# A change to a kernel

A Trainium2 kernel in raw Bass. Each change is traced through the code before it is run; then its result is given, and at the end why.

## The inputs

The reference program's inputs, by name, type and shape:

~~~text
x: float32 [16, 256, 256]
cond_1024: float32 [16, 256]
L0_cond_Wm: float32 [256, 1536]
L0_cond_bm: float32 [1536]
L0_cond_Lam_re: float32 [64]
L0_cond_Lam_im: float32 [64]
L0_cond_B_re: float32 [64, 256]
L0_cond_B_im: float32 [64, 256]
L0_cond_C_re: float32 [256, 64]
L0_cond_C_im: float32 [256, 64]
L0_cond_D_diag: float32 [256]
L0_cond_log_step: float32 [64]
L0_cond_Wc: float32 [256, 512]
L0_cond_bc: float32 [512]
L0_cond_W1: float32 [256, 1024]
L0_cond_b1: float32 [1024]
L0_cond_W2: float32 [1024, 256]
L0_cond_b2: float32 [256]
~~~

## The kernel

This version passes the check below. Parts that the changes do not touch are left out, as marked.

~~~python
from contextlib import ExitStack
import concourse.bass as bass
from concourse import mybir
F32 = mybir.dt.float32
F32R = mybir.dt.float32r
ALU = mybir.AluOpType
ACT = mybir.ActivationFunctionType
LN_EPS = 1e-5
P = 128
TWO_PI_A = 6.28125
TWO_PI_B = 0.0019350051879882812
TWO_PI_C = 3.019916050561733e-07
INV_TWO_PI = 0.15915494309189535
TWO_PI_BELOW = 6.283185005187988
ROUND_TO_1 = 12582912.0
ROUND_TO_256TH = 49152.0
E_BASE = 2.7182817459106445
E_REST = 3.0367860004432146e-08
def cond_seq_kernel(nc, x, t, Wm, bm, Lam_re, Lam_im, B_re, B_im, C_re, C_im, D_diag, log_step,
                    Wc, bc, W1, b1, W2, b2, out):
    NB, L, D = x.shape
    S = Lam_re.shape[0]
    F = W1.shape[1]
    SEQ = 2
    GT = SEQ * L
    NG = NB // SEQ
    NT = GT // P
    TS = L // P
    ND = D // P
    NF = F // P
    NM = Wm.shape[1] // P
    NCC = Wc.shape[1] // P
    HS = 4
    assert 2 * S == P and GT == 512 and NG >= 6
    with ExitStack() as ctx:
        def sb(name, shape, dt=F32):
            return ctx.enter_context(nc.sbuf_tensor(name, shape, dt))
        def sem(name):
            return ctx.enter_context(nc.semaphore(name))
        ps_h = ctx.enter_context(nc.psum_tensor("ps_h", [P, 2, GT], F32))
        ps_ff = ctx.enter_context(nc.psum_tensor("ps_ff", [P, ND, GT], F32))
        ps_p = ctx.enter_context(nc.psum_tensor("ps_p", [P, SEQ, GT], F32))
        ps_q = ctx.enter_context(nc.psum_tensor("ps_q", [P, SEQ, GT], F32))
        ident = sb("ident", [P, P])
        steps = sb("steps", [P, L])
        sign = sb("sign", [P, 1])
        twice_sign = sb("twice_sign", [P, 1])
        ln_eps = sb("ln_eps", [P, NT])
        minus_half = sb("minus_half", [P, NT])
        e_base = sb("e_base", [P, 1])
        c_rows = sb("c_rows", [P, ND, P])
        b_first = sb("b_first", [P, D])
        b_second = sb("b_second", [P, D])
        w1 = sb("w1", [P, ND, F])
        w1h, w1l = sb("w1h", [P, ND, F], F32R), sb("w1l", [P, ND, F], F32R)
        w2h, w2l = sb("w2h", [P, NF, D], F32R), sb("w2l", [P, NF, D], F32R)
        wm = sb("wm", [P, ND, NM * P])
        wc = sb("wc", [P, ND, NCC * P])
        NV1, NV2 = 3 + NM, NCC + ND + ND + NF
        vec_rows1, vec_rows2 = sb("vec_rows1", [NV1, P]), sb("vec_rows2", [NV2, P])
        vecs = sb("vecs", [P, NV1 + NV2])
# ... lines 62 to 68 left out
        shift_v = sb("shift_v", [P, ND, NB])
        gate_b2 = sb("gate_b2", [P, ND, NB])
        sc = sb("sc", [P, 32])
        turn_f = sb("turn_f", [P, L])
        turn_c = sb("turn_c", [P, L])
        turns = sb("turns", [P, 2, L])
        turns_w = sb("turns_w", [P, 2, L])
        turns_r = sb("turns_r", [P, 2, L])
        cos_t = sb("cos_t", [P, L])
        sin_raw = sb("sin_raw", [P, L])
        sin_t = sb("sin_t", [P, L])
        decay = sb("decay", [P, L])
        b_bar = sb("b_bar", [P, D])
        b_tmp = sb("b_tmp", [P, D])
        bT = sb("bT", [P, ND, P])
        bTh, bTl = sb("bTh", [P, ND, P], F32R), sb("bTl", [P, ND, P], F32R)
        cT = sb("cT", [P, ND, P])
        cTh, cTl = sb("cTh", [P, ND, P], F32R), sb("cTl", [P, ND, P], F32R)
        carried = [sb(f"carried{n}", [P, 1]) for n in range(2)]
# ... lines 88 to 114 left out
        x_loaded = [sem("x0_loaded"), sem("x1_loaded"), sem("x2_loaded"), sem("x_rest_loaded")]
# ... lines 116 to 120 left out
        wm_loaded = sem("wm_loaded")
# ... lines 122 to 124 left out
        pool_consts = sem("pool_consts")
        vec_consts = sem("vec_consts")
        own_step = sem("own_step")
        vecs_turned = sem("vecs_turned")
        vecs_made = sem("vecs_made")
        dt_raised = sem("dt_raised")
        re_dt_made = sem("re_dt_made")
        mag_raised = sem("mag_raised")
        turns_made = sem("turns_made")
        trig_made = sem("trig_made")
        mod_a_summed = sem("mod_a_summed")
        gate_a_summed = sem("gate_a_summed")
        gate_a_made = sem("gate_a_made")
        mod_a_made = sem("mod_a_made")
        b_bar_made = sem("b_bar_made")
        b_turned = sem("b_turned")
        b_high = sem("b_high")
        b_low = sem("b_low")
        c_turned = sem("c_turned")
        c_high = sem("c_high")
        c_low = sem("c_low")
        mod_summed = sem("mod_summed")
        mod_made = sem("mod_made")
        vecs2_made = sem("vecs2_made")
# ... lines 149 to 191 left out
        HIGH, LOW = slice(0, S), slice(S, P)
        V_LAM_RE, V_LAM_IM, V_LOG_STEP, V_BM = range(4)
        V_BC = NV1
        V_DD, V_B2, V_B1 = range(V_BC + NCC, V_BC + NCC + 3 * ND, ND)
        vec = lambda r: vecs[:, r:r + 1]
        SHIFT_A, SCALE_A, GATE_A, SHIFT_F, SCALE_F, GATE_F = range(0, NM, ND)
        SCALE_C, SHIFT_C = range(NM, NM + NCC, ND)
        NA = 2 * ND
        N_VEC_LOADS, N_BC_LOADS = 5, 2 + 4
        POOL_CONSTS, VEC_CONSTS = 3, 7
        def seq(tile, n):
            return tile[..., n * L:(n + 1) * L]
        def bank(ps, n, d):
            return ps[:, n, d * L:(d + 1) * L]
        def at_batch(table, ct, g, n):
            return table[:, ct, bass.ds(g * SEQ + n, 1)]
        def rows(g):
            return xs[:, bass.ds(g, 1)].rearrange("p g n d -> p (g n) d")
        def run(eng, fill, tick, last):
            fill()
            with eng.Fori(3, NG - 1) as k:
                tick(k)
            for k in range(NG - 1, last + 1):
                tick(k)
        def has(k, lag):
            return not isinstance(k, int) or 0 <= k - lag < NG
        block = ctx.enter_context(nc.Block())
        @block.sync
        def _(sp):
            def load_vec(rows_tile, r, a, done):
                a = a.rearrange("(r p) -> r p", p=P)
                sp.dma_start(rows_tile[r:r + a.shape[0], :], a).then_inc(done, 16)
            sp.dma_start(xs[:, 0], x_rows[0]).then_inc(x_loaded[0], 16)
            for r, a in ((V_LAM_RE, Lam_re), (V_LAM_IM, Lam_im), (V_LOG_STEP, log_step)):
                sp.dma_start(vec_rows1[r:r + 1, :].rearrange("o (h s) -> o h s", s=S),
# ... lines 227 to 229 left out
            wm_cols = Wm.rearrange("(k p) n -> p k n", p=P)
            sp.dma_start(wm[:, :, 0:NA * P], wm_cols[:, :, 0:NA * P]).then_inc(wa_loaded, 16)
            for half, first, second in ((HIGH, B_re, B_im), (LOW, B_im, B_re)):
                sp.dma_start(b_first[half, :], first).then_inc(bc_loaded, 16)
                sp.dma_start(b_second[half, :], second).then_inc(bc_loaded, 16)
            sp.dma_start(wm[:, :, NA * P:2 * NA * P], wm_cols[:, :, NA * P:2 * NA * P]).then_inc(wb_loaded, 16)
            sp.dma_start(c_rows[:, :, 0:S], C_re.rearrange("(k p) s -> p k s", p=P)).then_inc(bc_loaded, 16)
            sp.dma_start(c_rows[:, :, S:P], C_im.rearrange("(k p) s -> p k s", p=P)).then_inc(bc_loaded, 16)
            for v_col, a in ((V_BC, bc), (V_DD, D_diag), (V_B2, b2), (V_B1, b1)):
                load_vec(vec_rows2, v_col - NV1, a, vecs2_loaded)
            sp.dma_start(wm[:, :, 2 * NA * P:], wm_cols[:, :, 2 * NA * P:]).then_inc(wm_loaded, 16)
            sp.dma_start(wc[:, :, :], Wc.rearrange("(k p) n -> p k n", p=P)).then_inc(wc_loaded, 16)
            sp.dma_start(xs[:, 1], x_rows[1]).then_inc(x_loaded[1], 16)
            sp.dma_start(w1[:, :, :], W1.rearrange("(k p) n -> p k n", p=P)).then_inc(w_loaded[0], 16)
            sp.dma_start(w2, W2.rearrange("(k p) n -> p k n", p=P)).then_inc(w_loaded[1], 16)
            for g in range(2, NG):
                sp.dma_start(xs[:, g], x_rows[g]).then_inc(x_loaded[min(g, 3)], 16)
            with sp.Fori(0, NG) as g:
                for n in range(2):
# ... lines 249 to 254 left out
        def _(pool):
            pool.iota(steps[:, :], [[1, L]], base=0, channel_multiplier=0,
                      allow_small_or_imprecise_dtypes=True).then_inc(pool_consts, 1)
            pool.wait_ge(pool_consts, 1)
            pool.memset(ident[:, :], 0.0).then_inc(pool_consts, 1)
            pool.wait_ge(pool_consts, 2)
            pool.affine_select(ident[:, :], ident[:, :], pattern=[[-1, P]], compare_op=ALU.not_equal,
                               fill=1.0, base=0, channel_multiplier=1).then_inc(pool_consts, 1)
            def rstd(i, count, tiles, stats_sem, mv, var, eps_sem, r, r_sem):
                pool.wait_ge(stats_sem, i * count + count)
                pool.tensor_tensor(var[:, tiles], mv[:, tiles, 1], ln_eps[:, tiles], ALU.add).then_inc(eps_sem, 1)
                pool.wait_ge(eps_sem, i + 1)
                pool.tensor_tensor(r[:, tiles], var[:, tiles], minus_half[:, tiles], ALU.pow).then_inc(r_sem, 1)
            def rstd_of_x(g):
                rstd(g, 2 * NT, slice(0, NT), stats_a_made, mv_a, var_a, var_a_eps, rstd_a, rstd_a_made)
            def rstd_of_y1(g):
                for n in range(SEQ):
                    rstd(g * SEQ + n, 2 * TS, slice(n * TS, (n + 1) * TS), stats_b_made, mv_b, var_b, var_b_eps,
                         rstd_b, rstd_b_made)
            def low_u(g, ns=range(SEQ)):
                for n in ns:
                    pool.wait_ge(u_high, g * SEQ + n + 1)
                    pool.tensor_tensor(seq(ul, n), seq(u, n), seq(uh, n).bitcast(F32), ALU.subtract).then_inc(u_low, 1)
            def low_weights(n):
                flat = [a[:, :, :].rearrange("p a b -> p (a b)") for a in ((w1, w1h, w1l), (h, w2h, w2l))[n]]
                for m in range(4):
                    full, high, low = (a[:, m * 512:(m + 1) * 512] for a in flat)
                    pool.wait_ge(w_high, 4 * n + m + 1)
                    pool.tensor_tensor(low, full, high.bitcast(F32), ALU.subtract).then_inc(w_low, 1)
            def low_h(c, f):
                i = c * NF + f
                pool.wait_ge(h_high, i + 1)
                if not (isinstance(c, int) and i < HS):
                    pool.wait_ge(f2_done, i + 1 - HS)
                pool.tensor_tensor(hl[:, f % HS, :], h[:, f % HS, :], hh[:, f % HS, :].bitcast(F32),
                                   ALU.subtract).then_inc(h_low, 1)
            def fill():
                pool.wait_ge(vec_consts, VEC_CONSTS)
                rstd_of_x(0)
                pool.wait_ge(vecs_made, 2)
                pool.tensor_tensor(sc[:, 0:1], e_base[:, :], vec(V_LOG_STEP), ALU.pow).then_inc(dt_raised, 1)
                pool.wait_ge(re_dt_made, 1)
                pool.tensor_tensor(sc[:, 4:5], e_base[:, :], sc[:, 3:4], ALU.pow).then_inc(mag_raised, 1)
                low_u(0, [0])
                pool.wait_ge(b_high, 2)
                pool.tensor_tensor(bTl[:, :, :], bT[:, :, :], bTh[:, :, :].bitcast(F32), ALU.subtract).then_inc(b_low, 1)
                low_u(0, [1])
                pool.wait_ge(c_high, 2)
                pool.tensor_tensor(cTl[:, :, :], cT[:, :, :], cTh[:, :, :].bitcast(F32), ALU.subtract).then_inc(c_low, 1)
                rstd_of_x(1)
                low_weights(0)
                rstd_of_y1(0)
                low_u(1)
                low_weights(1)
                low_h(0, 0)
                low_h(0, 1)
                rstd_of_x(2)
                low_h(0, 2)
                low_h(0, 3)
                low_u(2)
                low_h(0, 4)
                rstd_of_y1(1)
                low_h(0, 5)
                low_h(0, 6)
                low_h(0, 7)
# ... lines 320 to 336 left out
        def _(dve):
            n_steps = [0]
            def step(ins):
                n_steps[0] += 1
                ins.then_inc(own_step, 1)
            def own():
                dve.wait_ge(own_step, n_steps[0])
            def carry(scratch):
                dve.tensor_copy(scratch[:, :], sign[:, :])
            def norm_stats(i, count, group_tiles, tiles, stats, mv, done):
                for n in tiles:
                    dve.bn_stats(stats[:, n, :], group_tiles[:, n, :]).then_inc(done, 1)
                dve.wait_ge(done, i * (2 * count) + count)
                carry(carried[1])
                for n in tiles:
                    dve.bn_aggr(mv[:, n, :], stats[:, n, :]).then_inc(done, 1)
            def stats_of_x(g):
                norm_stats(g, NT, rows(g), range(NT), stats_a, mv_a, stats_a_made)
            def normalise_x(g):
                dve.wait_ge(rstd_a_made, g + 1)
                for n in range(NT):
                    dve.tensor_scalar(xn[:, n, :], rows(g)[:, n, :], mv_a[:, n, 0:1], rstd_a[:, n:n + 1],
                                      ALU.subtract, ALU.mult).then_inc(xn_made, 1)
            def normalise_y1(g, tiles=range(NT)):
                for n in tiles:
                    if n % TS == 0:
                        dve.wait_ge(rstd_b_made, g * SEQ + n // TS + 1)
                    dve.tensor_scalar(yn[:, n, :], rows(g)[:, n, :], mv_b[:, n, 0:1], rstd_b[:, n:n + 1],
                                      ALU.subtract, ALU.mult).then_inc(yn_made, 1)
            def high_u(g):
                for n in range(SEQ):
                    dve.wait_ge(u_made, (g * SEQ + n + 1) * ND)
                    dve.tensor_copy(seq(uh, n), seq(u, n)).then_inc(u_high, 1)
            def add_to_rows(g, n, done):
                half = rows(g)[:, TS * n:TS * (n + 1), :]
                dve.tensor_tensor(half, half, ps_q[:, n, :].rearrange("p (j d) -> p j d", d=D), ALU.add).then_inc(done, 1)
            def rotate_and_scan(g):
                for n in range(SEQ):
                    s = g * SEQ + n
                    dve.wait_ge(bu_swapped, s * 2 + 2)
                    dve.tensor_tensor(seq(rot_c, n), bank(ps_p, n, 0), cos_t[:, :], ALU.mult).then_inc(rotated, 1)
                    dve.tensor_tensor(seq(rot_s, n), seq(bu_sw, n), sin_t[:, :], ALU.mult).then_inc(rotated, 1)
                    dve.wait_ge(rotated, s * 3 + 2)
                    dve.tensor_tensor(seq(drive, n), seq(rot_c, n), seq(rot_s, n), ALU.add).then_inc(rotated, 1)
                    dve.wait_ge(rotated, s * 3 + 3)
                    dve.tensor_tensor_scan(seq(z, n), decay[:, :], seq(drive, n), 0.0,
                                           ALU.mult, ALU.add).then_inc(scanned, 1)
            def make_state(g):
                for n in range(SEQ):
                    s = g * SEQ + n
                    dve.wait_ge(scanned, s + 1)
                    dve.tensor_tensor(seq(back_c, n), seq(z, n), cos_t[:, :], ALU.mult).then_inc(rotated_back, 1)
                    dve.wait_ge(z_swapped, s * 2 + 2)
                    dve.tensor_tensor(seq(back_s, n), seq(z_sw, n), sin_t[:, :], ALU.mult).then_inc(rotated_back, 1)
                    dve.wait_ge(rotated_back, s * 2 + 2)
                    dve.tensor_tensor(seq(state, n), seq(back_c, n), seq(back_s, n), ALU.subtract).then_inc(state_made, 1)
                    dve.wait_ge(state_made, s + 1)
                    dve.tensor_copy(seq(state_h, n), seq(state, n)).then_inc(state_high, 1)
                    dve.wait_ge(state_high, s + 1)
                    dve.tensor_tensor(seq(state_l, n), seq(state, n), seq(state_h, n).bitcast(F32), ALU.subtract)\
                       .then_inc(state_low, 1)
            def add_skip(g, ns=range(SEQ)):
                for n in ns:
                    dve.wait_ge(a_summed, g * SEQ + n + 1)
                    for d in range(ND):
                        dve.scalar_tensor_tensor(out=seq(a_sum[:, d], n), in0=seq(u[:, d], n), scalar=vec(V_DD + d),
                                                 in1=bank(ps_p, n, d), op0=ALU.mult, op1=ALU.add).then_inc(a_sum_made, 1)
            def add_gated(g):
                for n in range(SEQ):
                    s = g * SEQ + n
                    dve.wait_ge(a_turned, s + 1)
                    add_to_rows(g, n, y1_made)
                    dve.wait_ge(y1_made, s + 1)
                    carry(carried[0])
                    norm_stats(s, TS, rows(g), range(n * TS, (n + 1) * TS), stats_b, mv_b, stats_b_made)
            def add_ff(g):
                for n in range(SEQ):
                    dve.wait_ge(ff_turned, g * SEQ + n + 1)
                    add_to_rows(g, n, out_made)
            def make_v(g, v_free, order):
                if v_free is not None:
                    dve.wait_ge(f1_done, v_free)
                for i, n in enumerate(order):
                    s = g * SEQ + n
                    if n == 0:
                        dve.wait_ge(v_made_act, g * ND + ND)
                    else:
                        dve.wait_ge(yn_turned, s + 1)
                        for d in range(ND):
                            dve.tensor_scalar(seq(v[:, d], n), bank(ps_q, n, d), at_batch(scale_v, d, g, n),
                                              at_batch(shift_v, d, g, n), ALU.mult, ALU.add).then_inc(v_made_dve, 1)
                        dve.wait_ge(v_made_dve, g * ND + ND)
                    dve.tensor_copy(seq(vh, n), seq(v, n)).then_inc(v_high, 1)
                    dve.wait_ge(v_high, g * SEQ + i + 1)
                    dve.tensor_tensor(seq(vl, n), seq(v, n), seq(vh, n).bitcast(F32), ALU.subtract).then_inc(v_low, 1)
            part = lambda ct: mod[:, ct:ct + ND, :]
            def add_bias(first, last, ps):
                step(dve.tensor_tensor(
                    mod[:, first:last, :], ps[:, first * NB:last * NB].rearrange("p (c b) -> p c b", b=NB),
                    vecs[:, V_BM + first:V_BM + last].unsqueeze(2).to_broadcast([P, last - first, NB]), ALU.add))
                own()
            def set_up():
                c = lambda n: sc[:, n:n + 1]
                lam_re, lam_im = vec(V_LAM_RE), vec(V_LAM_IM)
                dve.memset(sign[HIGH, :], 1.0).then_inc(vec_consts, 1)
                dve.memset(sign[LOW, :], -1.0).then_inc(vec_consts, 1)
                dve.memset(ln_eps[:, :], LN_EPS).then_inc(vec_consts, 1)
                dve.memset(minus_half[:, :], -0.5).then_inc(vec_consts, 1)
                dve.memset(e_base[:, :], E_BASE).then_inc(vec_consts, 1)
                dve.memset(twice_sign[HIGH, :], 2.0).then_inc(vec_consts, 1)
                dve.memset(twice_sign[LOW, :], -2.0).then_inc(vec_consts, 1)
                dve.wait_ge(vec_consts, VEC_CONSTS)
                dve.wait_ge(x_loaded[0], 16)
                stats_of_x(0)
                dve.wait_ge(vecs_turned, 1)
                dve.tensor_copy(vecs[:, 0:NV1], ps_p[:, 0, 0:NV1]).then_inc(vecs_made, 1)
                dve.tensor_copy(t_cols[:, :, :], ps_p[:, 1, 0:ND * NB].rearrange("p (k b) -> p k b", b=NB))\
                   .then_inc(vecs_made, 1)
                dve.wait_ge(vecs_made, 2)
                step(dve.tensor_scalar(c(1), vec(V_LOG_STEP), E_REST, 1.0, ALU.mult, ALU.add))
                normalise_x(0)
                own()
                dve.wait_ge(dt_raised, 1)
                step(dve.tensor_tensor(c(2), c(0), c(1), ALU.mult))
                own()
                dve.tensor_tensor(c(3), lam_re, c(2), ALU.mult).then_inc(re_dt_made, 1)
                step(dve.tensor_tensor(c(5), lam_im, c(2), ALU.mult))
                own()
                step(dve.tensor_scalar(c(6), c(5), INV_TWO_PI, ROUND_TO_256TH, ALU.mult, ALU.add))
                own()
                step(dve.tensor_scalar(c(7), c(6), -ROUND_TO_256TH, None, ALU.add))
                own()
                step(dve.tensor_scalar(turn_f[:, :], steps[:, :], c(7), None, ALU.mult))
                step(dve.scalar_tensor_tensor(out=c(8), in0=c(7), scalar=-TWO_PI_A, in1=c(5), op0=ALU.mult, op1=ALU.add))
                own()
                step(dve.tensor_scalar(turns_w[:, 0, :], turn_f[:, :], ROUND_TO_1, -ROUND_TO_1, ALU.add, ALU.add))
                step(dve.scalar_tensor_tensor(out=c(9), in0=c(7), scalar=-TWO_PI_B, in1=c(8), op0=ALU.mult, op1=ALU.add))
                own()
                step(dve.tensor_tensor(turn_c[:, :], turn_f[:, :], turns_w[:, 0, :], ALU.subtract))
                step(dve.scalar_tensor_tensor(out=c(10), in0=c(7), scalar=-TWO_PI_C, in1=c(9), op0=ALU.mult, op1=ALU.add))
                own()
                step(dve.tensor_scalar(c(11), c(10), INV_TWO_PI, None, ALU.mult))
                own()
                step(dve.scalar_tensor_tensor(out=turns[:, 0, :], in0=steps[:, :], scalar=c(11), in1=turn_c[:, :],
                                              op0=ALU.mult, op1=ALU.add))
                own()
                step(dve.tensor_scalar(turns[:, 1, :], turns[:, 0, :], 0.25, None, ALU.add))
                own()
                step(dve.tensor_scalar(turns_w[:, :, :], turns[:, :, :], ROUND_TO_1, -ROUND_TO_1, ALU.add, ALU.add))
                own()
                dve.tensor_tensor(turns_r[:, :, :], turns[:, :, :], turns_w[:, :, :], ALU.subtract).then_inc(turns_made, 1)
                dve.wait_ge(mod_a_summed, 1)
                add_bias(0, NA, ps_h[:, 0, :])
                dve.tensor_scalar(scale_a[:, :, :], part(SCALE_A), 1.0, None, ALU.add).then_inc(mod_a_made, 1)
                step(dve.tensor_scalar(c(13), c(3), E_REST, 1.0, ALU.mult, ALU.add))
                step(dve.tensor_tensor(c(15), lam_re, lam_re, ALU.mult))
                own()
                dve.wait_ge(mag_raised, 1)
                step(dve.tensor_tensor(c(12), c(4), c(13), ALU.mult))
                step(dve.scalar_tensor_tensor(out=c(16), in0=lam_im, scalar=lam_im, in1=c(15), op0=ALU.mult, op1=ALU.add))
                own()
                step(dve.tensor_scalar(decay[:, :], steps[:, :], 0.0, c(12), ALU.mult, ALU.add))
                step(dve.reciprocal(c(17), c(16)))
                dve.wait_ge(trig_made, 2)
                step(dve.tensor_scalar(c(14), sin_raw[:, 1:2], c(12), None, ALU.mult))
                step(dve.tensor_scalar(c(18), cos_t[:, 1:2], c(12), -1.0, ALU.mult, ALU.add))
                own()
                step(dve.tensor_tensor(c(19), c(14), lam_im, ALU.mult))
                step(dve.tensor_tensor(c(21), c(18), lam_im, ALU.mult))
                own()
                step(dve.scalar_tensor_tensor(out=c(22), in0=c(14), scalar=lam_re, in1=c(21), op0=ALU.mult,
                                              op1=ALU.subtract))
                step(dve.scalar_tensor_tensor(out=c(20), in0=c(18), scalar=lam_re, in1=c(19), op0=ALU.mult, op1=ALU.add))
                own()
                step(dve.tensor_scalar(c(23), c(22), c(17), sign[:, :], ALU.mult, ALU.mult))
                step(dve.tensor_tensor(c(24), c(20), c(17), ALU.mult))
                own()
                dve.wait_ge(bc_loaded, 16 * N_BC_LOADS)
                step(dve.tensor_scalar(b_tmp[:, :], b_second[:, :], c(23), None, ALU.mult))
                own()
                dve.scalar_tensor_tensor(out=b_bar[:, :], in0=b_first[:, :], scalar=c(24), in1=b_tmp[:, :],
                                         op0=ALU.mult, op1=ALU.subtract).then_inc(b_bar_made, 1)
                step(dve.tensor_scalar(sin_t[:, :], sin_raw[:, :], sign[:, :], None, ALU.mult))
                high_u(0)
                dve.wait_ge(gate_a_summed, 1)
                add_bias(NA, NA + ND, ps_h[:, 1, :])
                dve.tensor_copy(carried[0][:, :], sign[:, :]).then_inc(gate_a_made, 1)
            def set_up_rest():
                dve.wait_ge(vecs2_made, 1)
                dve.wait_ge(mod_summed, 1)
                add_bias(NA + ND, NM + NCC, ps_ff[:, 0, :])
                step(dve.tensor_scalar(scale_f1[:, :, :], part(SCALE_F), 1.0, None, ALU.add))
                own()
                step(dve.tensor_tensor(shift_v1[:, :, :], part(SHIFT_C), scale_f1[:, :, :], ALU.mult))
                own()
                dve.scalar_tensor_tensor(out=scale_v[:, :, :], in0=part(SCALE_C), scalar=1.0, in1=scale_f1[:, :, :],
                                         op0=ALU.add, op1=ALU.mult).then_inc(mod_made, 1)
                dve.tensor_tensor(shift_v[:, :, :], shift_v1[:, :, :], part(SHIFT_F), ALU.add).then_inc(mod_made, 1)
                dve.tensor_tensor(gate_b2[:, :, :], part(GATE_F),
                                  vecs[:, V_B2:V_B2 + ND].unsqueeze(2).to_broadcast([P, ND, NB]), ALU.mult)\
                   .then_inc(mod_made, 1)
                dve.wait_ge(mod_made, 3)
            def fill():
                set_up()
                dve.wait_ge(x_loaded[1], 16)
                stats_of_x(1)
                rotate_and_scan(0)
                make_state(0)
                add_skip(0, [0])
                normalise_x(1)
                add_skip(0, [1])
                add_gated(0)
                normalise_y1(0, range(TS))
                set_up_rest()
                high_u(1)
                normalise_y1(0, range(TS, NT))
                make_v(0, None, (0, 1))
                rotate_and_scan(1)
                dve.wait_ge(x_loaded[2], 16)
                stats_of_x(2)
                make_state(1)
                add_skip(1)
                normalise_x(2)
                high_u(2)
                add_gated(1)
                normalise_y1(1)
                rotate_and_scan(2)
                make_v(1, NF, (0, 1))
                make_state(2)
                dve.wait_ge(x_loaded[3], 16 * (NG - 3))
                stats_of_x(3)
            def tick(k):
# ... lines 569 to 590 left out
        def _(act):
            def gelu(c, f):
                i = c * NF + f
                act.wait_ge(f1_done, i + 1)
                if not (isinstance(c, int) and i < HS):
                    act.wait_ge(h_low, i + 1 - HS)
                    act.wait_ge(f2_done, i + 1 - HS)
                act.activation(h[:, f % HS, :], ps_h[:, f % 2, :], ACT.Gelu_apprx_tanh, bias=vec(V_B1 + f))\
                   .then_inc(h_made, 1)
                act.activation(hh[:, f % HS, :], ps_h[:, f % 2, :], ACT.Gelu_apprx_tanh, bias=vec(V_B1 + f))\
                   .then_inc(h_high, 1)
            def swap_halves(dst, src, done):
                act.activation(dst[HIGH, :], src[LOW, :], ACT.Copy).then_inc(done, 1)
                act.activation(dst[LOW, :], src[HIGH, :], ACT.Copy).then_inc(done, 1)
            def swap_drive(g):
                for n in range(SEQ):
                    act.wait_ge(bu_summed, g * SEQ + n + 1)
                    swap_halves(seq(bu_sw, n), bank(ps_p, n, 0), bu_swapped)
            def swap_scanned(g, ns=range(SEQ)):
                for n in ns:
                    act.wait_ge(scanned, g * SEQ + n + 1)
                    swap_halves(seq(z_sw, n), seq(z, n), z_swapped)
            def make_u(g):
                for n in range(SEQ):
                    act.wait_ge(xn_turned, g * SEQ + n + 1)
                    for d in range(ND):
                        act.activation(seq(u[:, d], n), bank(ps_p, n, d), ACT.Identity,
                                       scale=at_batch(scale_a, d, g, n),
                                       bias=at_batch(mod, SHIFT_A + d, g, n)).then_inc(u_made, 1)
            def gate_a(g, n):
                for d in range(ND):
                    act.wait_ge(a_sum_made, (g * SEQ + n) * ND + d + 1)
                    act.activation(seq(a_gated[:, d], n), seq(a_sum[:, d], n), ACT.Copy,
                                   scale=at_batch(mod, GATE_A + d, g, n)).then_inc(a_gated_made, 1)
            def first_v(g):
                act.wait_ge(yn_turned, g * SEQ + 1)
                for d in range(ND):
                    act.activation(seq(v[:, d], 0), bank(ps_q, 0, d), ACT.Identity, scale=at_batch(scale_v, d, g, 0),
                                   bias=at_batch(shift_v, d, g, 0)).then_inc(v_made_act, 1)
            def gate_ff(g):
                act.wait_ge(f2_done, g * NF + NF)
                for n in range(SEQ):
                    for d in range(ND):
                        act.activation(seq(ff[:, d], n), seq(ps_ff[:, d], n), ACT.Identity,
                                       scale=at_batch(mod, GATE_F + d, g, n),
                                       bias=at_batch(gate_b2, d, g, n)).then_inc(ff_made, 1)
            def high_weights(n):
                act.wait_ge(w_loaded[n], 16)
                full = w1[:, :, :].rearrange("p a b -> p (a b)") if n == 0 else h[:, :, :].rearrange("p a b -> p (a b)")
                high = (w1h, w2h)[n][:, :, :].rearrange("p a b -> p (a b)")
                for m in range(4):
                    act.activation(high[:, m * 512:(m + 1) * 512], full[:, m * 512:(m + 1) * 512], ACT.Copy)\
                       .then_inc(w_high, 1)
            def fill():
                act.preload_act_table(ACT.Sin)
                act.wait_ge(turns_made, 1)
                act.activation(sin_raw[:, :], turns_r[:, 0, :], ACT.Sin, scale=TWO_PI_BELOW).then_inc(trig_made, 1)
                act.activation(cos_t[:, :], turns_r[:, 1, :], ACT.Sin, scale=TWO_PI_BELOW).then_inc(trig_made, 1)
                act.wait_ge(mod_a_made, 1)
                make_u(0)
                act.preload_act_table(ACT.Gelu_apprx_tanh)
                act.wait_ge(c_turned, 1)
                act.activation(vecs[:, NV1:], ps_q[:, 1, D:D + NV2], ACT.Copy).then_inc(vecs2_made, 1)
                act.wait_ge(vecs2_made, 1)
                act.wait_ge(b_turned, 1)
                b_cols = ps_q[:, 0, 0:D].rearrange("p (k d) -> p k d", d=P)
                act.activation(bT[:, :, :], b_cols, ACT.Copy).then_inc(b_high, 1)
                act.activation(bTh[:, :, :], b_cols, ACT.Copy).then_inc(b_high, 1)
                act.wait_ge(vec_consts, VEC_CONSTS)
                c_cols = ps_q[:, 1, 0:D].rearrange("p (k d) -> p k d", d=P)
                act.activation(cT[:, :, :], c_cols, ACT.Copy, scale=twice_sign[:, :]).then_inc(c_high, 1)
                act.activation(cTh[:, :, :], c_cols, ACT.Copy, scale=twice_sign[:, :]).then_inc(c_high, 1)
                swap_drive(0)
                swap_scanned(0)
                high_weights(0)
                act.wait_ge(gate_a_made, 1)
                gate_a(0, 0)
                gate_a(0, 1)
                make_u(1)
                high_weights(1)
                act.wait_ge(mod_made, 3)
                first_v(0)
                swap_drive(1)
                act.wait_ge(w_low, 8)
                gelu(0, 0)
                gelu(0, 1)
                swap_scanned(1)
                gelu(0, 2)
                gelu(0, 3)
                gate_a(1, 0)
                gate_a(1, 1)
                gelu(0, 4)
                make_u(2)
                gelu(0, 5)
                swap_drive(2)
                gelu(0, 6)
                first_v(1)
                swap_scanned(2, [0])
                gelu(0, 7)
                swap_scanned(2, [1])
# ... lines 691 to 720 left out
        def _(pe):
            def split_product(dst, wh, wl, ah, al, start, stop):
                pe.matmul(dst, wl, ah, start=start, stop=False)
                pe.matmul(dst, wh, al, start=False, stop=False)
                return pe.matmul(dst, wh, ah, start=False, stop=stop)
            def f1(c, f, cols=slice(0, GT)):
                i = c * NF + f
                if f == 0:
                    pe.wait_ge(v_low, c * SEQ + (cols.stop // L))
                if not (isinstance(c, int) and i < 2):
                    pe.wait_ge(h_high, i - 1)
                fs = slice(f * P, (f + 1) * P)
                for kt in range(ND):
                    last = split_product(ps_h[:, f % 2, cols], w1h[:, kt, fs], w1l[:, kt, fs], vh[:, kt, cols],
                                         vl[:, kt, cols], kt == 0, kt == ND - 1)
                if cols.stop == GT:
                    last.then_inc(f1_done, 1)
            def f2(c, f):
                pe.wait_ge(h_low, c * NF + f + 1)
                for d in range(ND):
                    cs = slice(d * P, (d + 1) * P)
                    last = split_product(ps_ff[:, d, :], w2h[:, f, cs], w2l[:, f, cs], hh[:, f % HS, :], hl[:, f % HS, :],
                                         f == 0, f == NF - 1)
                last.then_inc(f2_done, 1)
            def turn_to_columns(ps, n, src, done):
                for d in range(ND):
                    for j in range(TS):
                        last = pe.transpose(bank(ps, n, d)[:, j * P:(j + 1) * P], src[:, n * TS + j, d * P:(d + 1) * P],
                                            ident[:, :])
                last.then_inc(done, 1)
            def turn_to_rows(n, src, done):
                for j in range(TS):
                    for d in range(ND):
                        last = pe.transpose(ps_q[:, n, j * D + d * P:j * D + (d + 1) * P],
                                            src[:, d, (n * TS + j) * P:(n * TS + j + 1) * P], ident[:, :])
                last.then_inc(done, 1)
            def turn_x(g, first=False, ns=range(SEQ)):
                for n in ns:
                    pe.wait_ge(xn_made, g * NT + (n + 1) * TS)
                    if not first:
                        pe.wait_ge(a_sum_made, ((g - 1) * SEQ + n + 1) * ND)
                    turn_to_columns(ps_p, n, xn, xn_turned)
            def turn_gated(g, after_ff=True, ns=range(SEQ)):
                for n in ns:
                    pe.wait_ge(a_gated_made, (g * SEQ + n + 1) * ND)
                    if after_ff:
                        pe.wait_ge(out_made, (g - 2) * SEQ + n + 1)
                    turn_to_rows(n, a_gated, a_turned)
            def turn_y1(g):
                for n in range(SEQ):
                    pe.wait_ge(yn_made, g * NT + (n + 1) * TS)
                    turn_to_columns(ps_q, n, yn, yn_turned)
            def turn_ff(g, after_v):
                for n in range(SEQ):
                    pe.wait_ge(ff_made, (g * SEQ + n + 1) * ND)
                    if after_v:
                        pe.wait_ge(v_low, (g + 2) * SEQ)
                    else:
                        pe.wait_ge(out_made, (g - 1) * SEQ + n + 1)
                    turn_to_rows(n, ff, ff_turned)
            def sum_drive(g):
                for n in range(SEQ):
                    pe.wait_ge(u_low, g * SEQ + n + 1)
                    for kt in range(ND):
                        last = split_product(bank(ps_p, n, 0), bTh[:, kt, :], bTl[:, kt, :], seq(uh[:, kt], n),
                                             seq(ul[:, kt], n), kt == 0, kt == ND - 1)
                    last.then_inc(bu_summed, 1)
            def sum_states(g):
                for n in range(SEQ):
                    pe.wait_ge(state_low, g * SEQ + n + 1)
                    for d in range(ND):
                        last = split_product(bank(ps_p, n, d), cTh[:, d, :], cTl[:, d, :], seq(state_h, n), seq(state_l, n),
                                             True, True)
                    last.then_inc(a_summed, 1)
            def modulate(tiles, ps, done):
                for ct in tiles:
                    w, m = (wm, ct) if ct < NM else (wc, ct - NM)
                    for kt in range(ND):
                        last = pe.matmul(ps[:, ct * NB:(ct + 1) * NB], w[:, kt, m * P:(m + 1) * P],
                                         t_cols[:, kt, :], start=(kt == 0), stop=(kt == ND - 1))
                if done is not None:
                    last.then_inc(done, 1)
            def fill():
                pe.wait_ge(pool_consts, POOL_CONSTS)
                pe.wait_ge(vecs_loaded, 16 * N_VEC_LOADS)
                pe.transpose(ps_p[:, 0, 0:NV1], vec_rows1[:, :], ident[0:NV1, 0:NV1])
                for d in range(ND):
                    last = pe.transpose(ps_p[:, 1, d * NB:(d + 1) * NB], t_rows[:, d * P:(d + 1) * P],
                                        ident[0:NB, 0:NB])
                last.then_inc(vecs_turned, 1)
                pe.wait_ge(wa_loaded, 16)
                pe.wait_ge(vecs_made, 2)
                modulate(range(NA), ps_h[:, 0, :], mod_a_summed)
                turn_x(0, first=True)
                pe.wait_ge(wb_loaded, 16)
                modulate(range(NA, NA + ND), ps_h[:, 1, :], gate_a_summed)
                modulate(range(NA + ND, 2 * NA), ps_ff[:, 0, :], None)
                pe.wait_ge(bc_loaded, 16 * N_BC_LOADS)
                pe.wait_ge(vecs2_loaded, 16 * 4)
                for d in range(ND):
                    pe.transpose(ps_q[:, 1, d * P:(d + 1) * P], c_rows[:, d, :], ident[:, :])
                pe.transpose(ps_q[:, 1, D:D + NV2], vec_rows2[:, :], ident[0:NV2, 0:NV2]).then_inc(c_turned, 1)
                pe.wait_ge(b_bar_made, 1)
                for d in range(ND):
                    last = pe.transpose(ps_q[:, 0, d * P:(d + 1) * P], b_bar[:, d * P:(d + 1) * P], ident[:, :])
                last.then_inc(b_turned, 1)
                pe.wait_ge(wm_loaded, 16)
                modulate(range(2 * NA, 2 * NA + ND), ps_ff[:, 0, :], None)
                pe.wait_ge(b_low, 1)
                sum_drive(0)
                pe.wait_ge(wc_loaded, 16)
                modulate(range(2 * NA + ND, NM + NCC), ps_ff[:, 0, :], mod_summed)
                pe.wait_ge(c_low, 1)
                sum_states(0)
                for n in range(SEQ):
                    turn_gated(0, after_ff=False, ns=[n])
                    turn_x(1, ns=[n])
                turn_y1(0)
                sum_drive(1)
                pe.wait_ge(w_low, 4)
                for n in range(SEQ):
                    for f in range(2):
                        f1(0, f, slice(n * L, (n + 1) * L))
                f1(0, 2)
                pe.wait_ge(w_low, 8)
                pe.wait_ge(mod_made, 3)
                f2(0, 0)
                f1(0, 3)
                f2(0, 1)
                sum_states(1)
                f1(0, 4)
                f2(0, 2)
                turn_x(2)
# ... lines 854 to 901 left out
_INS = ['x', 'cond_1024'] + ['L0_cond_' + n for n in (
    'Wm', 'bm', 'Lam_re', 'Lam_im', 'B_re', 'B_im', 'C_re', 'C_im', 'D_diag', 'log_step', 'Wc', 'bc', 'W1', 'b1', 'W2', 'b2')]
def kernel(**inputs):
# ... lines 905 to 909 left out
    for name in _INS:
        a = np.ascontiguousarray(inputs[name])
        arrays["in_" + name] = a
        args.append(nc.dram_tensor("in_" + name, a.shape, mybir.dt.from_np(a.dtype), kind="ExternalInput").ap())
    shape = inputs["x"].shape
    args.append(nc.dram_tensor("out_y", shape, F32, kind="ExternalOutput").ap())
# ... lines 916 to 919 left out
~~~

## The check

Each version is built for the chip and then run in the instruction-level simulator with its race detector on. The run must end, and the outputs must be finite and agree with the reference within bounds. A version can fail by a data race, a semaphore race, a deadlock, NaN or inf, wrong values, a read of memory that it has not written, or a refusal by the build. The simulator fills memory that was never written with NaN and refuses most reads of bytes that still belong to an earlier tile.

## Change 1, to the kernel above

~~~diff
--- before.py
+++ after.py
@@ -45,6 +45,7 @@
         steps = sb("steps", [P, L])
         sign = sb("sign", [P, 1])
         twice_sign = sb("twice_sign", [P, 1])
+        two_pi = sb("two_pi", [P, 1])
         ln_eps = sb("ln_eps", [P, NT])
         minus_half = sb("minus_half", [P, NT])
         e_base = sb("e_base", [P, 1])
@@ -75,7 +76,7 @@
         turns_w = sb("turns_w", [P, 2, L])
         turns_r = sb("turns_r", [P, 2, L])
         cos_t = sb("cos_t", [P, L])
-        sin_raw = sb("sin_raw", [P, L])
+        trig1 = sb("trig1", [P, 2, 1])
         sin_t = sb("sin_t", [P, L])
         decay = sb("decay", [P, L])
         b_bar = sb("b_bar", [P, D])
@@ -131,6 +132,7 @@
         re_dt_made = sem("re_dt_made")
         mag_raised = sem("mag_raised")
         turns_made = sem("turns_made")
+        trig1_made = sem("trig1_made")
         trig_made = sem("trig_made")
         mod_a_summed = sem("mod_a_summed")
         gate_a_summed = sem("gate_a_summed")
@@ -198,7 +200,7 @@
         SCALE_C, SHIFT_C = range(NM, NM + NCC, ND)
         NA = 2 * ND
         N_VEC_LOADS, N_BC_LOADS = 5, 2 + 4
-        POOL_CONSTS, VEC_CONSTS = 3, 7
+        POOL_CONSTS, VEC_CONSTS = 3, 9
         def seq(tile, n):
             return tile[..., n * L:(n + 1) * L]
         def bank(ps, n, d):
@@ -301,8 +303,8 @@
                 low_u(0, [1])
                 pool.wait_ge(c_high, 2)
                 pool.tensor_tensor(cTl[:, :, :], cT[:, :, :], cTh[:, :, :].bitcast(F32), ALU.subtract).then_inc(c_low, 1)
+                low_weights(0)
                 rstd_of_x(1)
-                low_weights(0)
                 rstd_of_y1(0)
                 low_u(1)
                 low_weights(1)
@@ -445,6 +447,8 @@
                 dve.memset(e_base[:, :], E_BASE).then_inc(vec_consts, 1)
                 dve.memset(twice_sign[HIGH, :], 2.0).then_inc(vec_consts, 1)
                 dve.memset(twice_sign[LOW, :], -2.0).then_inc(vec_consts, 1)
+                dve.memset(two_pi[HIGH, :], TWO_PI_BELOW).then_inc(vec_consts, 1)
+                dve.memset(two_pi[LOW, :], -TWO_PI_BELOW).then_inc(vec_consts, 1)
                 dve.wait_ge(vec_consts, VEC_CONSTS)
                 dve.wait_ge(x_loaded[0], 16)
                 stats_of_x(0)
@@ -466,25 +470,30 @@
                 own()
                 step(dve.tensor_scalar(c(7), c(6), -ROUND_TO_256TH, None, ALU.add))
                 own()
-                step(dve.tensor_scalar(turn_f[:, :], steps[:, :], c(7), None, ALU.mult))
                 step(dve.scalar_tensor_tensor(out=c(8), in0=c(7), scalar=-TWO_PI_A, in1=c(5), op0=ALU.mult, op1=ALU.add))
                 own()
-                step(dve.tensor_scalar(turns_w[:, 0, :], turn_f[:, :], ROUND_TO_1, -ROUND_TO_1, ALU.add, ALU.add))
                 step(dve.scalar_tensor_tensor(out=c(9), in0=c(7), scalar=-TWO_PI_B, in1=c(8), op0=ALU.mult, op1=ALU.add))
                 own()
-                step(dve.tensor_tensor(turn_c[:, :], turn_f[:, :], turns_w[:, 0, :], ALU.subtract))
                 step(dve.scalar_tensor_tensor(out=c(10), in0=c(7), scalar=-TWO_PI_C, in1=c(9), op0=ALU.mult, op1=ALU.add))
                 own()
                 step(dve.tensor_scalar(c(11), c(10), INV_TWO_PI, None, ALU.mult))
-                own()
-                step(dve.scalar_tensor_tensor(out=turns[:, 0, :], in0=steps[:, :], scalar=c(11), in1=turn_c[:, :],
-                                              op0=ALU.mult, op1=ALU.add))
-                own()
-                step(dve.tensor_scalar(turns[:, 1, :], turns[:, 0, :], 0.25, None, ALU.add))
-                own()
-                step(dve.tensor_scalar(turns_w[:, :, :], turns[:, :, :], ROUND_TO_1, -ROUND_TO_1, ALU.add, ALU.add))
-                own()
-                dve.tensor_tensor(turns_r[:, :, :], turns[:, :, :], turns_w[:, :, :], ALU.subtract).then_inc(turns_made, 1)
+                def to_turns(t):
+                    step(dve.tensor_scalar(turn_f[:, t], steps[:, t], c(7), None, ALU.mult))
+                    own()
+                    step(dve.tensor_scalar(turns_w[:, 0, t], turn_f[:, t], ROUND_TO_1, -ROUND_TO_1, ALU.add, ALU.add))
+                    own()
+                    step(dve.tensor_tensor(turn_c[:, t], turn_f[:, t], turns_w[:, 0, t], ALU.subtract))
+                    own()
+                    step(dve.scalar_tensor_tensor(out=turns[:, 0, t], in0=steps[:, t], scalar=c(11), in1=turn_c[:, t],
+                                                  op0=ALU.mult, op1=ALU.add))
+                    own()
+                    step(dve.tensor_scalar(turns[:, 1, t], turns[:, 0, t], 0.25, None, ALU.add))
+                    own()
+                    step(dve.tensor_scalar(turns_w[:, :, t], turns[:, :, t], ROUND_TO_1, -ROUND_TO_1, ALU.add, ALU.add))
+                    own()
+                    dve.tensor_tensor(turns_r[:, :, t], turns[:, :, t], turns_w[:, :, t], ALU.subtract)\
+                       .then_inc(turns_made, 1)
+                to_turns(slice(1, 2))
                 dve.wait_ge(mod_a_summed, 1)
                 add_bias(0, NA, ps_h[:, 0, :])
                 dve.tensor_scalar(scale_a[:, :, :], part(SCALE_A), 1.0, None, ALU.add).then_inc(mod_a_made, 1)
@@ -495,11 +504,10 @@
                 step(dve.tensor_tensor(c(12), c(4), c(13), ALU.mult))
                 step(dve.scalar_tensor_tensor(out=c(16), in0=lam_im, scalar=lam_im, in1=c(15), op0=ALU.mult, op1=ALU.add))
                 own()
-                step(dve.tensor_scalar(decay[:, :], steps[:, :], 0.0, c(12), ALU.mult, ALU.add))
                 step(dve.reciprocal(c(17), c(16)))
-                dve.wait_ge(trig_made, 2)
-                step(dve.tensor_scalar(c(14), sin_raw[:, 1:2], c(12), None, ALU.mult))
-                step(dve.tensor_scalar(c(18), cos_t[:, 1:2], c(12), -1.0, ALU.mult, ALU.add))
+                dve.wait_ge(trig1_made, 1)
+                step(dve.tensor_scalar(c(14), trig1[:, 0, :], c(12), None, ALU.mult))
+                step(dve.tensor_scalar(c(18), trig1[:, 1, :], c(12), -1.0, ALU.mult, ALU.add))
                 own()
                 step(dve.tensor_tensor(c(19), c(14), lam_im, ALU.mult))
                 step(dve.tensor_tensor(c(21), c(18), lam_im, ALU.mult))
@@ -516,8 +524,10 @@
                 own()
                 dve.scalar_tensor_tensor(out=b_bar[:, :], in0=b_first[:, :], scalar=c(24), in1=b_tmp[:, :],
                                          op0=ALU.mult, op1=ALU.subtract).then_inc(b_bar_made, 1)
-                step(dve.tensor_scalar(sin_t[:, :], sin_raw[:, :], sign[:, :], None, ALU.mult))
                 high_u(0)
+                to_turns(slice(0, L))
+                step(dve.tensor_scalar(decay[:, :], steps[:, :], 0.0, c(12), ALU.mult, ALU.add))
+                own()
                 dve.wait_ge(gate_a_summed, 1)
                 add_bias(NA, NA + ND, ps_h[:, 1, :])
                 dve.tensor_copy(carried[0][:, :], sign[:, :]).then_inc(gate_a_made, 1)
@@ -538,19 +548,20 @@
                 dve.wait_ge(mod_made, 3)
             def fill():
                 set_up()
-                dve.wait_ge(x_loaded[1], 16)
-                stats_of_x(1)
+                dve.wait_ge(trig_made, 2)
                 rotate_and_scan(0)
                 make_state(0)
                 add_skip(0, [0])
-                normalise_x(1)
+                dve.wait_ge(x_loaded[1], 16)
+                stats_of_x(1)
                 add_skip(0, [1])
                 add_gated(0)
+                normalise_x(1)
                 normalise_y1(0, range(TS))
                 set_up_rest()
-                high_u(1)
                 normalise_y1(0, range(TS, NT))
                 make_v(0, None, (0, 1))
+                high_u(1)
                 rotate_and_scan(1)
                 dve.wait_ge(x_loaded[2], 16)
                 stats_of_x(2)
@@ -643,37 +654,39 @@
                        .then_inc(w_high, 1)
             def fill():
                 act.preload_act_table(ACT.Sin)
+                act.wait_ge(vec_consts, VEC_CONSTS)
                 act.wait_ge(turns_made, 1)
-                act.activation(sin_raw[:, :], turns_r[:, 0, :], ACT.Sin, scale=TWO_PI_BELOW).then_inc(trig_made, 1)
-                act.activation(cos_t[:, :], turns_r[:, 1, :], ACT.Sin, scale=TWO_PI_BELOW).then_inc(trig_made, 1)
+                act.activation(trig1[:, :, :], turns_r[:, :, 1:2], ACT.Sin, scale=TWO_PI_BELOW).then_inc(trig1_made, 1)
                 act.wait_ge(mod_a_made, 1)
                 make_u(0)
-                act.preload_act_table(ACT.Gelu_apprx_tanh)
-                act.wait_ge(c_turned, 1)
-                act.activation(vecs[:, NV1:], ps_q[:, 1, D:D + NV2], ACT.Copy).then_inc(vecs2_made, 1)
-                act.wait_ge(vecs2_made, 1)
                 act.wait_ge(b_turned, 1)
                 b_cols = ps_q[:, 0, 0:D].rearrange("p (k d) -> p k d", d=P)
                 act.activation(bT[:, :, :], b_cols, ACT.Copy).then_inc(b_high, 1)
                 act.activation(bTh[:, :, :], b_cols, ACT.Copy).then_inc(b_high, 1)
-                act.wait_ge(vec_consts, VEC_CONSTS)
+                act.wait_ge(c_turned, 1)
                 c_cols = ps_q[:, 1, 0:D].rearrange("p (k d) -> p k d", d=P)
                 act.activation(cT[:, :, :], c_cols, ACT.Copy, scale=twice_sign[:, :]).then_inc(c_high, 1)
                 act.activation(cTh[:, :, :], c_cols, ACT.Copy, scale=twice_sign[:, :]).then_inc(c_high, 1)
+                act.activation(vecs[:, NV1:], ps_q[:, 1, D:D + NV2], ACT.Copy).then_inc(vecs2_made, 1)
+                act.wait_ge(vecs2_made, 1)
+                act.wait_ge(turns_made, 2)
+                act.activation(cos_t[:, :], turns_r[:, 1, :], ACT.Sin, scale=TWO_PI_BELOW).then_inc(trig_made, 1)
+                act.activation(sin_t[:, :], turns_r[:, 0, :], ACT.Sin, scale=two_pi[:, :]).then_inc(trig_made, 1)
                 swap_drive(0)
                 swap_scanned(0)
                 high_weights(0)
                 act.wait_ge(gate_a_made, 1)
                 gate_a(0, 0)
                 gate_a(0, 1)
+                act.preload_act_table(ACT.Gelu_apprx_tanh)
                 make_u(1)
                 high_weights(1)
                 act.wait_ge(mod_made, 3)
                 first_v(0)
-                swap_drive(1)
                 act.wait_ge(w_low, 8)
                 gelu(0, 0)
                 gelu(0, 1)
+                swap_drive(1)
                 swap_scanned(1)
                 gelu(0, 2)
                 gelu(0, 3)
@@ -814,33 +827,33 @@
                 turn_x(0, first=True)
                 pe.wait_ge(wb_loaded, 16)
                 modulate(range(NA, NA + ND), ps_h[:, 1, :], gate_a_summed)
-                modulate(range(NA + ND, 2 * NA), ps_ff[:, 0, :], None)
+                pe.wait_ge(b_bar_made, 1)
+                for d in range(ND):
+                    last = pe.transpose(ps_q[:, 0, d * P:(d + 1) * P], b_bar[:, d * P:(d + 1) * P], ident[:, :])
+                last.then_inc(b_turned, 1)
                 pe.wait_ge(bc_loaded, 16 * N_BC_LOADS)
                 pe.wait_ge(vecs2_loaded, 16 * 4)
                 for d in range(ND):
                     pe.transpose(ps_q[:, 1, d * P:(d + 1) * P], c_rows[:, d, :], ident[:, :])
                 pe.transpose(ps_q[:, 1, D:D + NV2], vec_rows2[:, :], ident[0:NV2, 0:NV2]).then_inc(c_turned, 1)
-                pe.wait_ge(b_bar_made, 1)
-                for d in range(ND):
-                    last = pe.transpose(ps_q[:, 0, d * P:(d + 1) * P], b_bar[:, d * P:(d + 1) * P], ident[:, :])
-                last.then_inc(b_turned, 1)
+                pe.wait_ge(b_low, 1)
+                sum_drive(0)
+                modulate(range(NA + ND, 2 * NA), ps_ff[:, 0, :], None)
                 pe.wait_ge(wm_loaded, 16)
                 modulate(range(2 * NA, 2 * NA + ND), ps_ff[:, 0, :], None)
-                pe.wait_ge(b_low, 1)
-                sum_drive(0)
+                pe.wait_ge(c_low, 1)
+                sum_states(0)
                 pe.wait_ge(wc_loaded, 16)
                 modulate(range(2 * NA + ND, NM + NCC), ps_ff[:, 0, :], mod_summed)
-                pe.wait_ge(c_low, 1)
-                sum_states(0)
                 for n in range(SEQ):
                     turn_gated(0, after_ff=False, ns=[n])
                     turn_x(1, ns=[n])
                 turn_y1(0)
-                sum_drive(1)
                 pe.wait_ge(w_low, 4)
                 for n in range(SEQ):
                     for f in range(2):
                         f1(0, f, slice(n * L, (n + 1) * L))
+                sum_drive(1)
                 f1(0, 2)
                 pe.wait_ge(w_low, 8)
                 pe.wait_ge(mod_made, 3)
~~~

### Trace

1. Hunks in order:
   - `two_pi` [P,1] added.
   - `sin_raw` [P,L] becomes `trig1` [P,2,1].
   - Semaphore `trig1_made` added.
   - `VEC_CONSTS` goes from 7 to 9.
   - Pool `fill`: `low_weights(0)` moves ahead of `rstd_of_x(1)`.
   - Two memsets of `two_pi` added.
   - The turns arithmetic becomes `to_turns(t)`, called with column 1, later with 0:L. It touches `turn_f`, `turn_c`, `turns`, `turns_w`, `turns_r`, `turns_made`.
   - c(14) and c(18) read `trig1`, and `decay` moves later. `sin_t` leaves the Vector queue.
   - Vector `fill`: `wait_ge(trig_made, 2)` added; `stats_of_x(1)`, `normalise_x(1)` and `high_u(1)` moved later.
   - Scalar `fill`: small Sin first, full Sin of `cos_t` and `sin_t` after the B and C copies, the `vecs` copy after `cTh`, table preload later, `swap_drive(1)` later.
   - PE `fill`: b transposes before c, `sum_drive(0)` and `sum_states(0)` ahead of some modulation, `sum_drive(1)` after the first f1 calls. Banks: ps_q 0 and 1, ps_p, ps_ff, ps_h.

2. Constants. The increments of `vec_consts` are sign 2, ln_eps 1, minus_half 1, e_base 1, twice_sign 2 and two_pi 2, giving 9. The wait matches. Both halves of `two_pi` are written, and ACT has `act.wait_ge(vec_consts, VEC_CONSTS)` before it reads the scale. The low half has a negative scale, so sin(-x) = -sin(x) reproduces the old multiplication by `sign`. The scale is a [P,1] fp32 operand, which the Trainium skill allows for ACTIVATE.

3. Could the second `to_turns` overwrite data still in use? In the first call the last instruction reads `turns` and `turns_w` and raises `turns_made` to 1, without a step. The Trainium skill says the DRAIN after each op does not make a same-engine read-after-write safe. Here ACT waits for `turns_made` 1, does the small Sin and raises `trig1_made`; DVE has `dve.wait_ge(trig1_made, 1)` before the second call. So the first subtraction and the ACT read of `turns_r` are both finished. Inside the function every dependent pair has `own()`. c(7) was settled by an earlier `own()`, and c(11) by the first `own()` within the first call. `turns_made` reaches 2 only after that chain, so ACT's wait for 2 is exact.

4. Uses of the tables. `trig1` is written in full, both rows, before c(14) and c(18). `decay` is followed by `own()`. `cos_t` and `sin_t` increment `trig_made` to 1 and 2, and DVE waits for 2 before `rotate_and_scan(0)`. No remaining reader of `sin_raw` is printed.

5. Does `add_skip(0)` read `vecs` too early? `vec(V_DD)` comes from the ACT copy, now after `cTh`. ACT waits for `vecs2_made` 1 before the full Sins, and DVE waits for `trig_made` 2, so the read is ordered.

6. Can DVE reach `rotate_and_scan(0)`?
   - `high_u(0)` needs `u_made` 2*ND, from `make_u(0)`, which needs `mod_a_made`, raised earlier on DVE, and `xn_turned` from `turn_x(0, first=True)`. Fine.
   - The `b_bar_made` increment precedes `high_u(0)`. PE turns b after `gate_a_summed`, and ACT copies it. Pool makes `b_low` after `low_u(0, [0])`, then does `low_u(0, [1])`.
   - PE turns c before it waits for `b_low`, so ACT passes `c_turned`.
   - ACT's wait for `turns_made` 2 needs only DVE, which by then needs nothing more from ACT.

   `sum_drive(0)` writes ps_p after `u_low`, hence after `make_u(0)` has read it. No cycle so far.

7. Pool order. `low_weights(0)` waits for `w_high` 1 to 4, from ACT `high_weights(0)`, which follows `swap_scanned(0)`. That needs `scanned` 2, from DVE `rotate_and_scan(0)`, which needs nothing of group 1. So Pool passes, then waits in `rstd_of_x(1)` for `stats_a_made` 16 (i=1, count 8), which `stats_of_x(1)` supplies. DVE reaches that after `add_skip(0, [0])`, which needs `a_summed` 1 from `sum_states(0)`; `c_low` precedes `low_weights(0)` on Pool. This swap holds no cycle.

8. Does moving `normalise_x(1)` behind `add_gated(0)` agree with PE's order? GT = 512 and SEQ = 2 give L = 256, NT = 4, TS = 2. DVE now runs `add_skip(0, [1])`, `add_gated(0)`, `normalise_x(1)`. PE is unchanged there: `turn_gated(0, after_ff=False, ns=[n])` then `turn_x(1, ns=[n])` for n = 0, 1.
   - n = 0: `turn_gated` waits for `a_gated_made` ND, which ACT gives in `gate_a(0, 0)`. `a_turned` becomes 1.
   - DVE in `add_gated(0)`, n = 0, waits for `a_turned` 1, adds, and does its statistics.
   - PE goes into `turn_x(1, ns=[0])`: `pe.wait_ge(xn_made, g * NT + (n + 1) * TS)` is 4 + 2 = 6. `xn_made` stands at 4 from `normalise_x(0)`.
   - DVE at n = 1: `dve.wait_ge(a_turned, s + 1)` is 2. The second increment comes from `turn_gated(0, ..., ns=[1])`, queued on PE behind `turn_x(1, ns=[0])`.
   - The only printed increment that takes `xn_made` from 4 to 6 is in `normalise_x(1)`, queued on DVE behind `add_gated(0)`.

   PE waits for DVE and DVE waits for PE. Earlier, `normalise_x(1)` stood before `add_skip(0, [1])`, so `xn_made` reached 8 in time. Neither ACT nor Pool increments either semaphore.

9. Could the left-out lines help? They hold the end of the PE fill and the ticks, all later in their queues, plus declarations. The two blocked queues are printed up to the blocked waits.

10. Remaining places. `high_u(1)` after `make_v(0)` and PE's `sum_drive(1)` after f1(0, 0) and f1(0, 1) agree: f1 needs `v_low` 1 and 2 and `w_low` 4, none of which needs `u_high` 3. ACT runs `swap_drive(1)` after gelu(0, 1), where `w_low` 8 needs Pool's `low_u(1)`, which follows `high_u(1)` on DVE. That order is consistent. None of these is reached.

11. Weighing. The table, constant and scalar changes close by their semaphores. The cycle of step 8 involves fixed queue orders and no timing, so it occurs on every schedule, in the fill of group 0. No race or bad read was found ahead of it. The forecast is a hang: PE held at `xn_made` 6 and DVE at `a_turned` 2.

Verdict before the run: it deadlocks (chance of passing: 2 in 100).

### Result

The version deadlocked.

~~~text
DeadlockException: Deadlock detected!
simulate(): machine quiescent with 37 timeline(s) still parked — deadlock:
  core 0 I-1246: parked on SemWait { wait: SyncWait { sync_type: semaphore, id: 145, ant_name: Some("xn_turned"), wait_mode: sem_ge_imm, wait_value: Some(3), wait_reg: None }, receive_overhead_ns: 8 }
  core 0 I-162: parked on SemWait { wait: SyncWait { sync_type: semaphore, id: 163, ant_name: Some("stats_b_made"), wait_mode: sem_ge_imm, wait_value: Some(8), wait_reg: None }, receive_overhead_ns: 35 }
[cut]
~~~

## Trying a fix

Step 8 found this fault. `xn_turned` 3 is ACT in `make_u(1)`, starved by PE's `turn_x(1, ns=[0])`; `stats_b_made` 8 is Pool in `rstd_of_y1(0)`, n = 1, starved by DVE's `add_gated(0)`. The cut hides the PE and DVE waits. `normalise_x(1)` must come ahead.

~~~diff
--- before.py
+++ after.py
@@ -556,6 +556,6 @@
                 stats_of_x(1)
                 add_skip(0, [1])
+                normalise_x(1)
                 add_gated(0)
-                normalise_x(1)
                 normalise_y1(0, range(TS))
                 set_up_rest()
~~~

`xn_made` reaches 8 before DVE waits for `a_turned`, so PE passes `turn_x(1)` and turns the second gated half. `normalise_x(1)` itself needs `rstd_a_made` 2, behind `low_weights(0)` on Pool; that needs `w_high` 4, which ACT gives before `gate_a(0, 0)`, so no new cycle forms. The moved `high_u(1)`, `sum_drive(1)` and `swap_drive(1)` are now reached and agree in order. A race hidden so far, or the unseen end of the fill, is the remaining risk. Chance of passing: 87 in 100.

The patched version passed the check.

The run confirms that the swap removes the deadlock and that no race, bad read or wrong value stood behind it in this check; the patched version was not run on a chip. It cures the fault, giving up only the change's placing of `normalise_x(1)` behind `add_gated(0)`, so DVE now meets the wait for `rstd_a_made` 2 ahead of the gated add. Just ahead of `add_skip(0, [1])` is another place, as in the kernel above.

## Why change 1 failed

The deciding rule comes from the code: each queue meets its waits in program order, so an increment queued behind a wait cannot help to meet it. Before the change, `normalise_x(1)` stood ahead of `add_skip(0, [1])`, so by the time DVE came to the waits of `add_gated(0)` it had already issued all that PE needs from it between its two gated turns. A chip would hang too, since the Trainium skill's page on debugging hangs names unsatisfiable semaphore waits as a cause (not run).

The trace in hindsight. Step 8 decided it, and its count holds. Recounting also confirms 9 for `VEC_CONSTS`, 16 for `stats_a_made` in `rstd_of_x(1)`, and `v_low` 1 and 2 for the first f1 calls.

Pool parked in `rstd_of_y1(0)` shows that it got past `low_weights(0)` and `rstd_of_x(1)`, as step 7 argued. The orders of step 10 lie behind the hang, so the failing run did not reach them; the patched version keeps them and passed. Step 9's list of the left-out lines is incomplete: lines 227 to 229 and 249 to 254, in the sync queue, are left out too. The cycle does not rest on any of them, since the PE and DVE queues are printed up to their blocked waits.

To carry over. When a producer is moved within one engine's queue past a loop that waits per sequence on another engine, interleave both queues trip by trip and check that the other engine's wait between its two increments can be met by work that neither stands behind the loop's next wait nor depends on it.
